# Reordered accumulation passes and finer-grained waits for the first tile's main matmuls on the tensor engine

A Trainium2 kernel in raw Bass, reviewed for correctness before it was run.

## The reference

~~~python
import numpy as np
import jax
import jax.numpy as jnp
def _softmax(x, axis=-1):
    return jax.nn.softmax(x, axis=axis)
def _gelu(x):
    return jax.nn.gelu(x, approximate=True)
def _silu(x):
    return jax.nn.silu(x)
def _sigmoid(x):
    return jax.nn.sigmoid(x)
def _layernorm(x, axis=-1, eps=1e-05):
    m = jnp.mean(x, axis=axis, keepdims=True)
    v = jnp.var(x, axis=axis, keepdims=True)
    return (x - m) / jnp.sqrt(v + eps)
def _scatter_add(tgt, idx, src, axis=0):
    return tgt.at[idx].add(src)
def _segment_sum(src, seg, n):
    return jax.ops.segment_sum(src, seg, n)
kernel_name = 'mk_adaln_ffn_d1_seqx_r8_4db4c5'
def setup_inputs(seed: int=0):
    np.random.seed(seed)
    _w = jnp.asarray
    def _rec_inputs():
        import jax
        import jax.numpy as jnp
        _rk = jax.random.key(seed)
        x = -7.109e-05 + 0.9999 * jax.random.normal(jax.random.fold_in(_rk, 1), (64, 32, 512), jnp.float32)
        _lenS = 32 - jax.random.randint(jax.random.fold_in(_rk, 7), (64,), 0, max(1, 32 // 4) + 1, jnp.int32)
        _lenS2 = 32 - jax.random.randint(jax.random.fold_in(_rk, 8), (64,), 0, max(1, 32 // 4) + 1, jnp.int32)
        itok_B_0_15 = jax.random.randint(jax.random.fold_in(_rk, 11), (64,), 0, 16, jnp.int32)
        return (x, itok_B_0_15)
    x, itok_B_0_15 = _rec_inputs()
    def _L0_cond_setup():
        import jax, jax.numpy as jnp
        import numpy as np
        B, C, T = (64, 32, 512)
        S, D = (16, 32)
        key = jax.random.key(seed)
        k1, k2, k3 = jax.random.split(key, 3)
        x = jax.random.normal(k1, (B, C, T), dtype=jnp.float32)
        condition = jax.random.randint(k2, (B,), 0, S, dtype=jnp.int64)
        bound = float(np.sqrt(6.0 / C))
        weights = jax.random.uniform(k3, (S, C, D), dtype=jnp.float32, minval=-bound, maxval=bound)
        return {'x': x, 'condition': condition, 'weights': weights}
    _L0_cond_all = _L0_cond_setup()
    _L0_cond_in = {k: v for k, v in _L0_cond_all.items() if k in ('weights',)}
    del _L0_cond_all
    def _L0_ffn_setup():
        import jax, jax.numpy as jnp
        import numpy as np
        BATCH, TOK, DIM, OUT = (4, 256, 512, 512)
        E, R, TOP_K = (8, 16, 2)
        SCALING = 16.0 / R
        key = jax.random.key(seed)
        ks = jax.random.split(key, 6)
        return {'x': jax.random.normal(ks[0], (BATCH, TOK, DIM), dtype=jnp.float32), 'W_base': jax.random.normal(ks[1], (OUT, DIM), dtype=jnp.float32) / np.sqrt(DIM), 'b_base': jax.random.normal(ks[2], (OUT,), dtype=jnp.float32) * 0.01, 'W_gate': jax.random.normal(ks[3], (E, DIM), dtype=jnp.float32) * 0.01, 'A': jax.random.normal(ks[4], (E, R, DIM), dtype=jnp.float32) / np.sqrt(DIM), 'B': jax.random.normal(ks[5], (OUT, OUT // OUT * R * 0 + R), dtype=jnp.float32)[None].repeat(E, 0) * 0.0 + jax.random.normal(ks[5], (E, OUT, R), dtype=jnp.float32) * 0.02}
    _L0_ffn_all = _L0_ffn_setup()
    _L0_ffn_in = {k: v for k, v in _L0_ffn_all.items() if k in ('W_base', 'b_base', 'W_gate', 'A', 'B')}
    del _L0_ffn_all
    return {'x': x, 'itok_B_0_15': itok_B_0_15, 'L0_cond_weights': _L0_cond_in['weights'], 'L0_ffn_W_base': _L0_ffn_in['W_base'], 'L0_ffn_b_base': _L0_ffn_in['b_base'], 'L0_ffn_W_gate': _L0_ffn_in['W_gate'], 'L0_ffn_A': _L0_ffn_in['A'], 'L0_ffn_B': _L0_ffn_in['B']}
def reference(x, itok_B_0_15, L0_cond_weights, L0_ffn_W_base, L0_ffn_b_base, L0_ffn_W_gate, L0_ffn_A, L0_ffn_B):
    import jax
    import jax.numpy as jnp
    def _L0_cond_ref(x, condition, weights):
        import jax, jax.numpy as jnp
        import numpy as np
        B, C, T = (64, 32, 512)
        S, D = (16, 32)
        W = weights[condition]
        return jnp.einsum('bct,bcd->bdt', x, W)
    def _L0_ffn_ref(x, W_base, b_base, W_gate, A, B):
        import jax, jax.numpy as jnp
        import numpy as np
        BATCH, TOK, DIM, OUT = (4, 256, 512, 512)
        E, R, TOP_K = (8, 16, 2)
        SCALING = 16.0 / R
        result = jnp.einsum('bnd,od->bno', x, W_base) + b_base
        logits = jnp.einsum('bnd,ed->bne', x, W_gate)
        probs = jax.nn.softmax(logits.astype(jnp.float32), axis=-1)
        top_p, top_i = jax.lax.top_k(probs, TOP_K)
        top_p = top_p / jnp.sum(top_p, axis=-1, keepdims=True)
        top_p = top_p.astype(x.dtype)
        route_w = jnp.sum(jax.nn.one_hot(top_i, E, dtype=x.dtype) * top_p[..., None], axis=-2)
        h = jnp.einsum('bnd,erd->bner', x, A)
        hw = h * route_w[..., None]
        delta = jnp.einsum('bner,eor->bno', hw, B)
        return result + delta * SCALING
    x = x + _L0_ffn_ref(_L0_cond_ref(x, itok_B_0_15, L0_cond_weights), L0_ffn_W_base, L0_ffn_b_base, L0_ffn_W_gate, L0_ffn_A, L0_ffn_B)
    return x
_drawn_inputs = setup_inputs
def setup_inputs(seed=0):
    import zlib
    import numpy as np
    out = dict(_drawn_inputs(seed))
    spreads = {}
    factors = {'L0_ffn_b_base': 8.0}
    for name, (base, spread) in spreads.items():
        noise = np.random.default_rng([zlib.crc32(name.encode()), seed]).standard_normal(out[name].shape)
        drawn = base * np.exp(spread * noise) if base else spread * noise
        out[name] = jnp.asarray(drawn.astype(out[name].dtype))
    for name, factor in factors.items():
        out[name] = (out[name] * factor).astype(out[name].dtype)
    return out
~~~

## The kernel before

This version passed the check below.

~~~python
import concourse.bass as bass
from concourse import mybir
from contextlib import ExitStack
def adaln_ffn_kernel(
    nc: bass.Bass,
    x: bass.AP,
    cond: bass.AP,
    cond_w: bass.AP,
    w_all: bass.AP,
    b_lora: bass.AP,
    bias: bass.AP,
    out: bass.AP,
):
    f32 = mybir.dt.float32
    f32r = mybir.dt.float32r
    i32 = mybir.dt.int32
    u32 = mybir.dt.uint32
    ALU = mybir.AluOpType
    ACT = mybir.ActivationFunctionType
    P = 128
    BATCHES, C, D = x.shape
    Q = P // C
    TILES = BATCHES // Q
    CHUNKS = D // P
    RANKS = b_lora.shape[0]
    E = w_all.shape[1] - D - RANKS
    R = RANKS // E
    OUT = D
    BASE, H, G = OUT // 2, RANKS // 2, E // 2
    HALF = BASE + H
    ALL = 2 * HALF + E
    SIDE = H + E
    PAIRS = TILES // 2
    LAST = TILES - 1
    STEPS = 3 * CHUNKS
    TURN_AT, LORA_AT = 4, 9
    LAST_TURN_AT = 1, 7
    WARM_UP = 14
    x_tiles = x.rearrange("(t q) c n -> t (q c) n", q=Q)
    out_tiles = out.rearrange("(t q) c n -> t (q c) n", q=Q)
    w_chunks = w_all.rearrange("(c p) n -> c p n", p=P)
    ctx = ExitStack()
    with ctx:
        def sb(name, shape, dt=f32):
            return ctx.enter_context(nc.sbuf_tensor(name, shape, dt))
        def ps(name):
            return ctx.enter_context(nc.psum_tensor(name, [P, 512], f32))
        def sem(name):
            return ctx.enter_context(nc.semaphore(name))
        x_in = [sb(f"x_in{i}", [P, D]) for i in range(2)]
        xb_all = sb("xb_all", [P, TILES * D])
        w_raw = sb("w_raw", [P, CHUNKS, ALL])
        w_hi = sb("w_hi", [P, CHUNKS, ALL], f32r)
        w_lo = sb("w_lo", [P, CHUNKS, ALL], f32r)
        b_raw = sb("b_raw", [P, OUT])
        b_hi = sb("b_hi", [P, OUT], f32r)
        b_lo = sb("b_lo", [P, OUT], f32r)
        bias_sb = sb("bias_sb", [P, OUT])
        warm = sb("warm", [P, 512], mybir.dt.bfloat16)
        ident = sb("ident", [P, P])
        diag_mask = sb("diag_mask", [P, Q, C])
        channel = sb("channel", [P, 1], i32)
        expert_ids = sb("expert_ids", [P, E])
        cond_sb = sb("cond_sb", [P, TILES], i32)
        row_ids = sb("row_ids", [P, TILES], i32)
        row_now = [sb(f"row_now{i}", [P, 1], i32) for i in range(2)]
        mixw = [sb(f"mixw{i}", [P, C]) for i in range(2)]
        mix = [sb(f"mix{i}", [P, Q, C]) for i in range(2)]
        y_hi = [sb(f"y_hi{i}", [P, D], f32r) for i in range(2)]
        y_lo = [sb(f"y_lo{i}", [P, D], f32r) for i in range(2)]
        hw = [sb(f"hw{i}", [P, RANKS]) for i in range(2)]
        hwT_hi = [sb(f"hwT_hi{i}", [P, P], f32r) for i in range(2)]
        hwT_lo = [sb(f"hwT_lo{i}", [P, P], f32r) for i in range(2)]
        top = sb("top", [P, 8])
        top_ids = sb("top_ids", [P, 8], u32)
        one_hot = sb("one_hot", [P, 2, E])
        second = sb("second", [P, 1])
        total = sb("total", [P, 1])
        weight = sb("weight", [P, 1])
        route = sb("route", [P, E])
        y_ps = [ps(f"y_ps{i}") for i in range(2)]
        main_ps = [ctx.enter_context(nc.psum_tensor(f"main_ps{i}", [P, 2, 512], f32)) for i in range(2)]
        hwT_ps = [ps(f"hwT_ps{i}") for i in range(2)]
        x_landed = [sem(f"x_landed{i}") for i in range(2)]
        cond_landed = sem("cond_landed")
        w_landed = [sem(f"w_landed{c}") for c in range(CHUNKS)]
        b_landed = sem("b_landed")
        bias_landed = sem("bias_landed")
        mixw_landed = [sem(f"mixw_landed{i}") for i in range(2)]
        warm_ready = sem("warm_ready")
        channel_ready = sem("channel_ready")
        cleared = sem("cleared")
        mask_ready = sem("mask_ready")
        experts_ready = sem("experts_ready")
        ident_ready = sem("ident_ready")
        rows_ready = sem("rows_ready")
        row_staged = sem("row_staged")
        mix_ready = sem("mix_ready")
        xb_ready = sem("xb_ready")
        w_hi_ready = sem("w_hi_ready")
        w_lo_ready = sem("w_lo_ready")
        b_hi_ready = sem("b_hi_ready")
        b_lo_ready = sem("b_lo_ready")
        first_y_done = sem("first_y_done")
        first_y_hi_ready = sem("first_y_hi_ready")
        first_y_lo_ready = sem("first_y_lo_ready")
        y_done = sem("y_done")
        y_hi_ready = sem("y_hi_ready")
        y_lo_ready = sem("y_lo_ready")
        main_done = sem("main_done")
        top_ready = sem("top_ready")
        ids_ready = sem("ids_ready")
        one_hot_ready = sem("one_hot_ready")
        second_ready = sem("second_ready")
        total_ready = sem("total_ready")
        weight_ready = sem("weight_ready")
        hw_ready = sem("hw_ready")
        hwT_done = sem("hwT_done")
        hwT_hi_ready = sem("hwT_hi_ready")
        hwT_lo_ready = sem("hwT_lo_ready")
        base_done = sem("base_done")
        result_ready = sem("result_ready")
        stored = sem("stored")
        def cols(buf, t):
            return buf[:, bass.ds(t * D, D)]
        def over_tiles(eng, step):
            for slot in range(2):
                step(slot, slot, 0)
            with eng.Fori(1, PAIRS - 1) as pair:
                for slot in range(2):
                    step(pair * 2 + slot, slot, pair)
            for slot in range(2):
                step(TILES - 2 + slot, slot, PAIRS - 1)
        def known(t):
            return isinstance(t, int)
        def held(eng, value):
            return value if known(value) else eng.to_reg(value)
        def at_least(t, n):
            return t >= n if known(t) else True
        def exists(t, ahead):
            return t + ahead < TILES if known(t) else True
        def first_halves():
            for h, bank in enumerate((y_ps[0], hwT_ps[0])):
                f = slice(h * D // 2, (h + 1) * D // 2)
                yield bank[:, 0:D // 2], y_hi[0][:, f], y_lo[0][:, f]
        block = ctx.enter_context(nc.Block())
        @block.sync
        def _(sp):
            def load_x(t, slot, pair):
                if at_least(t, 2):
                    sp.wait_ge(y_done, t - 1)
                    sp.wait_ge(xb_ready, t - 1)
                sp.dma_start(x_in[slot][:, :], x_tiles[t, :, :]).then_inc(x_landed[slot], 16)
            def load_w(c):
                sp.dma_start(w_raw[:, c, :], w_chunks[c, :, :]).then_inc(w_landed[c], 16)
            def store(t, slot, pair):
                sp.wait_ge(result_ready, t + 1)
                sp.dma_start(out_tiles[t, :, :], cols(xb_all, t)).then_inc(stored, 16)
            sp.dma_start(cond_sb[:, :], cond).then_inc(cond_landed, 16)
            load_x(0, 0, 0)
            load_w(0)
            sp.wait_ge(rows_ready, 1)
            load_w(1)
            load_x(1, 1, 0)
            load_w(2)
            sp.dma_start(bias_sb[:, :], bias.to_broadcast([P, OUT])).then_inc(bias_landed, 16)
            load_w(3)
            sp.dma_start(b_raw[:, :], b_lora).then_inc(b_landed, 16)
            LEAD = 4
            for t in range(2, LEAD):
                load_x(t, t % 2, t // 2)
            with sp.Fori(0, (TILES - LEAD) // 2) as pair:
                for slot in range(2):
                    load_x(pair * 2 + LEAD + slot, slot, pair + LEAD // 2)
                    store(pair * 2 + slot, slot, pair)
            for t in range(TILES - LEAD, LAST):
                store(t, t % 2, t // 2)
            for half in range(2):
                n = slice(half * BASE, (half + 1) * BASE)
                sp.wait_ge(result_ready, LAST + half + 1)
                sp.dma_start(out_tiles[LAST, :, n], cols(xb_all, LAST)[:, n]).then_inc(stored, 16)
            sp.wait_ge(stored, 16 * (TILES + 1))
        @block.gpsimd
        def _(pool):
            for q in range(Q):
                last = pool.iota(channel[q * C:(q + 1) * C, :], [[0, 1]], base=0, channel_multiplier=1)
            last.then_inc(channel_ready, 1)
            def gather(t, slot):
                if known(t):
                    ids = row_ids[:, t:t + 1]
                    if t >= 2:
                        pool.wait_ge(mix_ready, t - 1)
                else:
                    ids = row_now[slot][:, :]
                    count = held(pool, t - 3)
                    pool.wait_ge(mix_ready, t - 1)
                    pool.tensor_copy(ids, row_ids[:, bass.ds(t, 1)]).then_inc(row_staged, 1)
                    pool.wait_ge(rows_ready, 1)
                    pool.wait_ge(row_staged, count)
                pool.indirect_dma_start(mixw[slot][:, :], None, cond_w,
                                        bass.IndirectOffsetOnAxis(ids, 0))\
                    .then_inc(mixw_landed[slot], 16)
            pool.wait_ge(rows_ready, 1)
            gather(0, 0)
            gather(1, 1)
            pool.memset(diag_mask[:, :, :], 0.0).then_inc(cleared, 1)
            pool.memset(ident[:, :], 0.0).then_inc(cleared, 1)
            pool.wait_ge(cleared, 2)
            for q in range(Q):
                last = pool.memset(diag_mask[q * C:(q + 1) * C, q, :], 1.0)
            last.then_inc(mask_ready, 1)
            pool.wait_ge(mask_ready, 1)
            pool.affine_select(out=ident[:, :], in_=ident[:, :], compare_op=ALU.not_equal, fill=1.0,
                               base=0, pattern=[[-1, P]], channel_multiplier=1).then_inc(ident_ready, 1)
            pool.wait_ge(ident_ready, 1)
            pool.iota(expert_ids[:, :], [[1, E]], base=0, channel_multiplier=0,
                      allow_small_or_imprecise_dtypes=True).then_inc(experts_ready, 1)
            def prepare(t, slot, pair):
                if not at_least(t, 1):
                    pool.wait_ge(bias_landed, 16)
                pool.wait_ge(x_landed[slot], pair * 16 + 16)
                pool.tensor_tensor(cols(xb_all, t), x_in[slot][:, :], bias_sb[:, :], ALU.add)\
                    .then_inc(xb_ready, 1)
                if exists(t, 2):
                    gather(t + 2, slot)
            over_tiles(pool, prepare)
        @block.scalar
        def _(act):
            def split_w(c):
                act.wait_ge(w_landed[c], 16)
                act.activation(w_hi[:, c, :], w_raw[:, c, :], ACT.Copy).then_inc(w_hi_ready, 1)
            def split_y(t, slot):
                act.wait_ge(y_done, t + 1)
                if at_least(t, 2):
                    act.wait_ge(main_done, t - 1)
                act.activation(y_hi[slot][:, :], y_ps[slot][:, :], ACT.Copy).then_inc(y_hi_ready, 1)
            def exp_second(t):
                act.wait_ge(top_ready, t + 1)
                act.activation(second[:, :], top[:, 0:1], ACT.Exp, bias=top[:, 1:2], scale=-1.0)\
                    .then_inc(second_ready, 1)
            def split_hwT(t, slot):
                act.wait_ge(hwT_done, t + 1)
                if at_least(t, 2):
                    act.wait_ge(base_done, t - 1)
                act.activation(hwT_hi[slot][:, :], hwT_ps[slot][:, 0:P], ACT.Copy)\
                    .then_inc(hwT_hi_ready, 1)
            split_w(0)
            split_w(1)
            for (y, hi, _), done, ready in zip(first_halves(), (first_y_done, y_done),
                                               (first_y_hi_ready, y_hi_ready)):
                act.wait_ge(done, 1)
                act.activation(hi, y, ACT.Copy).then_inc(ready, 1)
            split_w(2)
            split_w(3)
            act.wait_ge(b_landed, 16)
            act.activation(b_hi[:, :], b_raw[:, :], ACT.Copy).then_inc(b_hi_ready, 1)
            def step(t, slot, pair):
                if at_least(t, 1):
                    exp_second(t - 1)
                if known(t) and t == LAST:
                    exp_second(LAST)
                if exists(t, 1):
                    split_y(t + 1, 1 - slot)
                if at_least(t, 1):
                    split_hwT(t - 1, 1 - slot)
            over_tiles(act, step)
            split_hwT(LAST, 1)
        @block.vector
        def _(dve):
            dve.memset(warm[:, :], 0.0).then_inc(warm_ready, 1)
            dve.wait_ge(cond_landed, 16)
            dve.wait_ge(channel_ready, 1)
            dve.scalar_tensor_tensor(out=row_ids[:, :], in0=cond_sb[:, :], scalar=float(C),
                                     in1=channel[:, 0:1].to_broadcast([P, TILES]),
                                     op0=ALU.mult, op1=ALU.add).then_inc(rows_ready, 1)
            def select(t, slot, pair):
                dve.wait_ge(mixw_landed[slot], pair * 16 + 16)
                dve.tensor_tensor(mix[slot][:, :, :], mixw[slot][:, :].unsqueeze(1).to_broadcast([P, Q, C]),
                                  diag_mask[:, :, :], ALU.mult).then_inc(mix_ready, 1)
            def low_w(c):
                dve.wait_ge(w_hi_ready, c + 1)
                dve.tensor_tensor(w_lo[:, c, :], w_raw[:, c, :], w_hi[:, c, :].bitcast(f32),
                                  ALU.subtract).then_inc(w_lo_ready, 1)
            def low_y(t, slot):
                dve.wait_ge(y_hi_ready, t + 1)
                dve.tensor_tensor(y_lo[slot][:, :], y_ps[slot][:, :], y_hi[slot][:, :].bitcast(f32),
                                  ALU.subtract).then_inc(y_lo_ready, 1)
            def route_tile(t, slot, h=None, logits=None):
                if h is None:
                    h, logits = main_ps[slot][:, :, BASE:HALF], main_ps[slot][:, 1, HALF:HALF + E]
                count = held(dve, t + 1)
                dve.wait_ge(experts_ready, 1)
                dve.wait_ge(main_done, count)
                dve.max(top[:, :], logits).then_inc(top_ready, 1)
                dve.wait_ge(experts_ready, 1)
                dve.wait_ge(top_ready, count)
                dve.max_index(top_ids[:, :], top[:, :], logits).then_inc(ids_ready, 1)
                dve.wait_ge(ids_ready, t + 1)
                dve.tensor_tensor(one_hot[:, :, :],
                                  expert_ids[:, :].unsqueeze(1).to_broadcast([P, 2, E]),
                                  top_ids[:, 0:2].unsqueeze(2).to_broadcast([P, 2, E]),
                                  ALU.is_equal).then_inc(one_hot_ready, 1)
                dve.wait_ge(second_ready, t + 1)
                dve.tensor_scalar(total[:, :], second[:, :], 1.0, None, ALU.add).then_inc(total_ready, 1)
                dve.wait_ge(one_hot_ready, t + 1)
                if at_least(t, 1):
                    dve.wait_ge(hw_ready, t)
                dve.scalar_tensor_tensor(out=route[:, :], in0=one_hot[:, 1, :], scalar=second[:, 0:1],
                                         in1=one_hot[:, 0, :], op0=ALU.mult, op1=ALU.add)
                dve.wait_ge(total_ready, t + 1)
                dve.reciprocal(weight[:, :], total[:, :]).then_inc(weight_ready, 1)
                dve.wait_ge(weight_ready, t + 1)
                dve.scalar_tensor_tensor(
                    out=hw[slot][:, :].rearrange("p (h e r) -> p h e r", h=2, e=G),
                    in0=h.rearrange("p h (e r) -> p h e r", e=G),
                    scalar=weight[:, 0:1],
                    in1=route[:, :].rearrange("p (h e) -> p h e", h=2).unsqueeze(3).to_broadcast([P, 2, G, R]),
                    op0=ALU.mult, op1=ALU.mult).then_inc(hw_ready, 1)
            def low_hwT(t, slot):
                dve.wait_ge(hwT_hi_ready, t + 1)
                dve.tensor_tensor(hwT_lo[slot][:, :], hwT_ps[slot][:, 0:P], hwT_hi[slot][:, :].bitcast(f32),
                                  ALU.subtract).then_inc(hwT_lo_ready, 1)
            def finish(t, slot):
                dve.wait_ge(base_done, t + 1)
                dve.wait_ge(xb_ready, t + 1)
                tile = cols(xb_all, t).rearrange("p (h n) -> p h n", h=2)
                dve.tensor_tensor(tile, main_ps[slot][:, :, 0:BASE], tile, ALU.add)\
                    .then_inc(result_ready, 1)
            low_w(0)
            dve.wait_ge(mask_ready, 1)
            select(0, 0, 0)
            low_w(1)
            for (y, hi, lo), have, ready in zip(first_halves(), (first_y_hi_ready, y_hi_ready),
                                                (first_y_lo_ready, y_lo_ready)):
                dve.wait_ge(have, 1)
                dve.tensor_tensor(lo, y, hi.bitcast(f32), ALU.subtract).then_inc(ready, 1)
            select(1, 1, 0)
            low_w(2)
            low_w(3)
            dve.wait_ge(b_hi_ready, 1)
            dve.tensor_tensor(b_lo[:, :], b_raw[:, :], b_hi[:, :].bitcast(f32), ALU.subtract)\
                .then_inc(b_lo_ready, 1)
            dve.wait_ge(experts_ready, 1)
            def step(t, slot, pair):
                if at_least(t, 1):
                    route_tile(t - 1, 1 - slot)
                if exists(t, 2):
                    select(t + 2, slot, pair + 1)
                last = known(t) and t == LAST
                if last:
                    side = y_ps[0][:, 0:2 * SIDE].rearrange("p (h n) -> p h n", h=2)
                    route_tile(LAST, 1, side[:, :, 0:H], side[:, 1, H:SIDE])
                if at_least(t, 1):
                    low_hwT(t - 1, 1 - slot)
                if exists(t, 1):
                    low_y(t + 1, 1 - slot)
                if last:
                    low_hwT(LAST, 1)
                if at_least(t, 1):
                    finish(t - 1, 1 - slot)
            over_tiles(dve, step)
            dve.wait_ge(xb_ready, TILES)
            for half in range(2):
                n = slice(half * BASE, (half + 1) * BASE)
                dve.wait_ge(base_done, LAST + half + 1)
                dve.tensor_tensor(cols(xb_all, LAST)[:, n], main_ps[1][:, half, 0:BASE],
                                  cols(xb_all, LAST)[:, n], ALU.add).then_inc(result_ready, 1)
        @block.tensor
        def _(pe):
            def mix_tile(t, slot, pair):
                pe.wait_ge(mix_ready, t + 1)
                pe.wait_ge(x_landed[slot], pair * 16 + 16)
                if at_least(t, 2):
                    pe.wait_ge(y_lo_ready, t - 1)
                for c in range(CHUNKS):
                    f = slice(c * P, (c + 1) * P)
                    dst = y_ps[slot][:, f]
                    if not at_least(t, 1) and c >= CHUNKS // 2:
                        dst = hwT_ps[0][:, (c - CHUNKS // 2) * P:(c - CHUNKS // 2 + 1) * P]
                    last = pe.matmul(dst, x_in[slot][:, f], mix[slot][:, :, :], start=True, stop=True)
                    if not at_least(t, 1) and c == CHUNKS // 2 - 1:
                        last.then_inc(first_y_done, 1)
                last.then_inc(y_done, 1)
            def operands(n, c, slot):
                y, w = ((y_hi, w_hi), (y_hi, w_lo), (y_lo, w_hi))[n]
                return y[slot][:, c * P:(c + 1) * P], w[:, c, :]
            def side_columns(w):
                first = w[:, BASE:BASE + SIDE]
                return bass.AP(first.tensor, first.offset, [first.ap[0], [HALF, 2], [1, SIDE]])
            def main(t, slot, passes):
                for i in passes:
                    c, n = divmod(i, 3)
                    if not at_least(t, 1) and n == 0:
                        pe.wait_ge(w_lo_ready, c + 1)
                        if c == CHUNKS // 2:
                            pe.wait_ge(y_lo_ready, 1)
                    y, w = operands(n, c, slot)
                    for half in range(2):
                        n_cols = HALF + half * E
                        last = pe.matmul(main_ps[slot][:, half, 0:n_cols], y,
                                         w[:, half * HALF:half * HALF + n_cols],
                                         start=i == 0, stop=i == STEPS - 1)
                if i == STEPS - 1:
                    last.then_inc(main_done, 1)
            def turn(t, slot):
                pe.wait_ge(hw_ready, t + 1)
                if at_least(t, 2):
                    pe.wait_ge(hwT_lo_ready, t - 1)
                pe.transpose(hwT_ps[slot][:, 0:P], hw[slot][:, :], ident[:, :]).then_inc(hwT_done, 1)
            def lora(t, slot, by_half=False):
                pe.wait_ge(hwT_lo_ready, t + 1)
                parts = ((hwT_hi, b_hi), (hwT_hi, b_lo), (hwT_lo, b_hi))
                order = [(n, half) for n in range(3) for half in range(2)]
                if by_half:
                    order.sort(key=lambda x: x[1])
                for n, half in order:
                    h, w = parts[n]
                    last = pe.matmul(main_ps[slot][:, half, 0:BASE], h[slot][:, :],
                                     w[:, half * BASE:(half + 1) * BASE],
                                     start=False, stop=n == 2, skip_group_check=True)
                    if (n, half) == order[-1] or by_half and n == 2:
                        last.then_inc(base_done, 1)
            pe.wait_ge(warm_ready, 1)
            for _ in range(WARM_UP):
                pe.matmul(hwT_ps[1][:, :], warm[:, 0:P], warm[:, :], start=True, stop=True)
            mix_tile(0, 0, 0)
            pe.wait_ge(ident_ready, 1)
            def begin(t, slot, pair):
                if not at_least(t, 1):
                    pe.wait_ge(first_y_lo_ready, 1)
                    return
                if exists(t, 1):
                    mix_tile(t + 1, 1 - slot, pair + slot)
                pe.wait_ge(y_lo_ready, t + 1)
                if at_least(t, 2):
                    pe.wait_ge(result_ready, t - 1)
            def step(t, slot, pair):
                if known(t) and t == LAST:
                    return
                begin(t, slot, pair)
                main(t, slot, range(0, TURN_AT))
                if at_least(t, 1):
                    turn(t - 1, 1 - slot)
                else:
                    mix_tile(1, 1, 0)
                main(t, slot, range(TURN_AT, LORA_AT))
                if at_least(t, 1):
                    if not at_least(t, 2):
                        pe.wait_ge(b_lo_ready, 1)
                    lora(t - 1, 1 - slot)
                main(t, slot, range(LORA_AT, STEPS))
            over_tiles(pe, step)
            pe.wait_ge(y_lo_ready, TILES)
            side = y_ps[0][:, 0:2 * SIDE].rearrange("p (h n) -> p h n", h=2)
            for i in range(STEPS):
                y, w = operands(i % 3, i // 3, 1)
                last = pe.matmul(side, y, side_columns(w), start=i == 0, stop=i == STEPS - 1)
            last.then_inc(main_done, 1)
            pe.wait_ge(result_ready, LAST - 1)
            for i in range(STEPS):
                y, w = operands(i % 3, i // 3, 1)
                for half in range(2):
                    pe.matmul(main_ps[1][:, half, 0:BASE], y, w[:, half * HALF:half * HALF + BASE],
                              start=i == 0, stop=i == STEPS - 1)
                if i == LAST_TURN_AT[0]:
                    turn(LAST - 1, 0)
                if i == LAST_TURN_AT[1]:
                    turn(LAST, 1)
                    lora(LAST - 1, 0)
            lora(LAST, 1, by_half=True)
def kernel(**inputs):
    import numpy as np
    import concourse.bacc as bacc
    from concourse import mybir as mb
    from concourse.bass_utils import run_bass_kernel_spmd as run
    batches, channels, features = inputs["x"].shape
    quarter = 128 // channels
    ranks = inputs["L0_ffn_A"].shape[0] * inputs["L0_ffn_A"].shape[1]
    half_out, half_e = features // 2, inputs["L0_ffn_A"].shape[0] // 2
    base, gate = np.asarray(inputs["L0_ffn_W_base"]), np.asarray(inputs["L0_ffn_W_gate"])
    down, up = np.asarray(inputs["L0_ffn_A"]), np.asarray(inputs["L0_ffn_B"])
    columns = []
    for h in range(2):
        experts = slice(h * half_e, (h + 1) * half_e)
        columns += [base[h * half_out:(h + 1) * half_out], down[experts].reshape(-1, features)]
    arrays = {
        "x": inputs["x"],
        "cond": np.repeat(np.asarray(inputs["itok_B_0_15"]).reshape(-1, quarter).T, channels, axis=0),
        "cond_w": inputs["L0_cond_weights"].reshape(-1, channels),
        "w_all": np.concatenate(columns + [gate], axis=0).T,
        "b_lora": up.transpose(0, 2, 1).reshape(ranks, -1),
        "bias": inputs["L0_ffn_b_base"].reshape(1, -1),
    }
    arrays = {name: np.ascontiguousarray(a) for name, a in arrays.items()}
    nc = bacc.Bacc("TRN2", target_bir_lowering=False, num_devices=1)
    args = [nc.dram_tensor(name, a.shape, mb.dt.from_np(a.dtype), kind="ExternalInput").ap()
            for name, a in arrays.items()]
    out = nc.dram_tensor("out", (batches, channels, features), mb.dt.float32, kind="ExternalOutput").ap()
    adaln_ffn_kernel(nc, *args, out)
    r = run(nc, [arrays], core_ids=[0])
    return r.results[0]["out"]
~~~

## The change

The change lets the tensor engine start tile 0's main product earlier. The six passes over the first two chunks are reordered so that those using `y_hi` run first and those using `y_lo` last. The single wait on `first_y_lo_ready` in `begin` is replaced by waits placed at the steps that need each operand. The pass order becomes the explicit lists `ORDER` and `FIRST_ORDER`; all later tiles keep their old order.

~~~diff
--- before.py
+++ after.py
@@ -31,9 +31,11 @@
     ALL = 2 * HALF + E
     SIDE = H + E
     PAIRS = TILES // 2
     LAST = TILES - 1
-    STEPS = 3 * CHUNKS
+    ORDER = [(c, n) for c in range(CHUNKS) for n in range(3)]
+    FIRST_ORDER = [(0, 0), (0, 1), (1, 0), (1, 1), (0, 2), (1, 2)] + ORDER[6:]
+    STEPS = len(ORDER)
     TURN_AT, LORA_AT = 4, 9
     LAST_TURN_AT = 1, 7
     WARM_UP = 14
     x_tiles = x.rearrange("(t q) c n -> t (q c) n", q=Q)
@@ -380,22 +382,29 @@
                     last = pe.matmul(dst, x_in[slot][:, f], mix[slot][:, :, :], start=True, stop=True)
                     if not at_least(t, 1) and c == CHUNKS // 2 - 1:
                         last.then_inc(first_y_done, 1)
                 last.then_inc(y_done, 1)
-            def operands(n, c, slot):
+            def operands(c, n, slot):
                 y, w = ((y_hi, w_hi), (y_hi, w_lo), (y_lo, w_hi))[n]
                 return y[slot][:, c * P:(c + 1) * P], w[:, c, :]
             def side_columns(w):
                 first = w[:, BASE:BASE + SIDE]
                 return bass.AP(first.tensor, first.offset, [first.ap[0], [HALF, 2], [1, SIDE]])
-            def main(t, slot, passes):
-                for i in passes:
-                    c, n = divmod(i, 3)
-                    if not at_least(t, 1) and n == 0:
-                        pe.wait_ge(w_lo_ready, c + 1)
-                        if c == CHUNKS // 2:
+            def main(t, slot, steps):
+                for i in steps:
+                    c, n = (FIRST_ORDER if not at_least(t, 1) else ORDER)[i]
+                    if not at_least(t, 1):
+                        if n == 1:
+                            pe.wait_ge(w_lo_ready, c + 1)
+                        if i == 0:
+                            pe.wait_ge(first_y_hi_ready, 1)
+                            pe.wait_ge(w_hi_ready, 1)
+                        if (c, n) == (0, 2):
+                            pe.wait_ge(first_y_lo_ready, 1)
+                        if (c, n) == (CHUNKS // 2, 0):
+                            pe.wait_ge(w_lo_ready, c + 1)
                             pe.wait_ge(y_lo_ready, 1)
-                    y, w = operands(n, c, slot)
+                    y, w = operands(c, n, slot)
                     for half in range(2):
                         n_cols = HALF + half * E
                         last = pe.matmul(main_ps[slot][:, half, 0:n_cols], y,
                                          w[:, half * HALF:half * HALF + n_cols],
@@ -426,9 +435,8 @@
             mix_tile(0, 0, 0)
             pe.wait_ge(ident_ready, 1)
             def begin(t, slot, pair):
                 if not at_least(t, 1):
-                    pe.wait_ge(first_y_lo_ready, 1)
                     return
                 if exists(t, 1):
                     mix_tile(t + 1, 1 - slot, pair + slot)
                 pe.wait_ge(y_lo_ready, t + 1)
@@ -452,14 +460,14 @@
             over_tiles(pe, step)
             pe.wait_ge(y_lo_ready, TILES)
             side = y_ps[0][:, 0:2 * SIDE].rearrange("p (h n) -> p h n", h=2)
             for i in range(STEPS):
-                y, w = operands(i % 3, i // 3, 1)
+                y, w = operands(*ORDER[i], 1)
                 last = pe.matmul(side, y, side_columns(w), start=i == 0, stop=i == STEPS - 1)
             last.then_inc(main_done, 1)
             pe.wait_ge(result_ready, LAST - 1)
             for i in range(STEPS):
-                y, w = operands(i % 3, i // 3, 1)
+                y, w = operands(*ORDER[i], 1)
                 for half in range(2):
                     pe.matmul(main_ps[1][:, half, 0:BASE], y, w[:, half * HALF:half * HALF + BASE],
                               start=i == 0, stop=i == STEPS - 1)
                 if i == LAST_TURN_AT[0]:
~~~

## The check

The check is the build for the chip, then a run in the instruction-level simulator with its race detector on. The run must end, and the outputs must be finite and agree with the reference within bounds. The ways it can end:

A. it passes
B. a data race: two accesses to the same memory (SBUF, PSUM or DRAM) that nothing orders, a PSUM bank conflict among them
C. a semaphore race: a wait that different increments can meet, or an increment or clear that is not ordered with a wait and can change what the wait sees
D. deadlock or hang: instructions wait on each other for ever, whether the build finds the cycle, the simulator stops, or the run times out
E. NaN or inf turns up in an output or on the way
F. wrong values: finite, but they differ from the reference by more than the check allows
G. a read of memory that was never written or still holds another tile's data, or an access out of bounds
H. the build refuses the kernel: no space, an operand or instruction that the hardware rules do not allow, or a check of the builder such as low-precision accumulation
I. the chip stops the program with an error

## The review, before the run

Numbers: TILES = 16, CHUNKS = 4, HALF = 320, STEPS = 12. `ORDER` equals the old `divmod(i, 3)`. `operands(c, n, slot)` and its three call sites agree, so tiles 1 to 15 and the tail compute the same products in the same order. Only tile 0 differs.

**Order of tile 0.** `FIRST_ORDER` is (0,0) (0,1) (1,0) (1,1) (0,2) (1,2), then `ORDER[6:]` = (2,0) (2,1) (2,2) (3,0) (3,1) (3,2). All twelve pairs occur once. `start` is at i = 0 and `stop` at i = 11, so the accumulation group is intact.

**Each step against its operands:**
- (0,0) needs `y_hi[0]` columns 0–127 and `w_hi` chunk 0. The waits on `first_y_hi_ready` and `w_hi_ready` 1 cover both.
- (0,1) and (1,1) wait for `w_lo_ready` 1 and 2. Safe.
- (1,0) needs `w_hi` chunk 1 and has no wait of its own. ScalarE runs `split_w(1)` before the activation that raises `first_y_hi_ready`, so in-order completion covers it. The passing version already relied on this kind of ordering: the `diag_mask` memsets signal only on the last, and `route` is covered by `weight_ready`.
- (0,2) waits for `first_y_lo_ready`. (1,2) follows it, and `w_hi` 0 and 1 are already ordered. Safe.
- (2,0) waits for `w_lo_ready` 3 and `y_lo_ready` 1. These imply `w_hi_ready` 3 and both halves of `y_hi[0]` and `y_lo[0]`. Safe.
- (2,1) and (2,2) are covered by the same waits.
- (3,0) reads `w_hi[:, 3, :]`, and no branch fires. n is 0, so `if n == 1` is skipped. i is 9. The pair is neither (0, 2) nor `(CHUNKS // 2, 0)`, which is (2,0).

**The doubtful place: (3,0).** The old code ran `pe.wait_ge(w_lo_ready, c + 1)` at n == 0 for every chunk, so chunk 3 waited for 4. Now that wait comes one step later, at (3,1), after both matmuls of (3,0) have been issued.

No earlier wait supplies the order:
- The highest `w_lo_ready` value awaited is 3, which reaches back only to `split_w(2)`.
- `y_lo_ready` 1 reaches the second-half `y_hi` activation, which precedes `split_w(2)` and `split_w(3)` on ScalarE.
- `mix_tile(1, 1, 0)` waits for `mix_ready` 2 and `x_landed[1]`; `select(1)` precedes `low_w(2)` on VectorE.
- `begin` returns at once for t = 0, and `turn` and `lora` are skipped.

The ScalarE write of `w_hi[:, 3, :]`, gated on `w_landed[3]`, is therefore unordered with the TensorE read. The Trainium skill ("Trainium Architecture — The Big Picture") says engines run in parallel and synchronise only through semaphores.

Timing may hide the fault. After `w_hi_ready` 3, VectorE still runs `low_w(2)` and TensorE six matmuls, while ScalarE needs one 648-column copy. The values could come out right if chunk 3 lands in time. A race detector following semaphore edges should still report the pair. If the DMA is late, the read would meet unwritten bytes.

**Other checks:**
- `main_ps[0]` is first used by tile 0; nothing reads it before `main_done` 1.
- `hwT_ps[0]` holds the second half of y. `turn(0, 0)` overwrites it in the next step, after the `y_lo_ready` wait. Safe.
- `y_hi[0]` is rewritten by `split_y(2)` only after `main_done` 1. Safe.
- Semaphores: no increment changed. `w_hi_ready` and `first_y_hi_ready` are raised only by ScalarE, in order, so the new waits are unambiguous.
- Deadlock: the new waits need only ScalarE and VectorE work that does not depend on tile 0's main product.
- Shapes, dtypes and column counts are unchanged. Reordering six fp32 additions is harmless numerically.

The least trusted place is `if n == 1: pe.wait_ge(w_lo_ready, c + 1)` as the only guard for chunk 3.

Chances: A 0.12, B 0.78, C 0.02, D 0.01, E 0.02, F 0.02, G 0.02, H 0.01, I 0.00.

Forecast: B

## The result

The version failed with a data race.

~~~text
RaceCondition: Single-core race (core 0)
READ(w_hi) without proper synchronization with prior op WRITE(w_hi) which is Activation instruction #6, but this READ is only synchronized with Activation instructions through #5.
Prior Instruction I-251 : ACT Activation wait:S[w_landed3]>=16 out=[dt.float32r@w_hi_set+1944:[[2592, 128], [1, 648]]] in=[dt.float32@w_raw_set+1944:[[2592, 128], [1, 648]], 0, 1, 0] func=ActivationFunctionType.Copy  update:S[w_hi_ready]++1
Current Instruction I-584 :  PE Matmult out=[dt.float32@main_ps0_set:[[1024, 128], [1, 320]]] in=[dt.float32r@w_hi_set+1944:[[2592, 128], [1, 320]], dt.float32r@y_hi0_set+384:[[512, 128], [1, 128]]] start_tensor_calc=False stop_tensor_calc=False tile_size=(128, 128) tile_position=(0, 0) 
~~~

## The repair

A later version passed the same check. Against the failing version:

~~~diff
--- before.py
+++ after.py
@@ -393,15 +393,15 @@
                 for i in steps:
                     c, n = (FIRST_ORDER if not at_least(t, 1) else ORDER)[i]
                     if not at_least(t, 1):
+                        if n == 0:
+                            pe.wait_ge(w_hi_ready, c + 1)
                         if n == 1:
                             pe.wait_ge(w_lo_ready, c + 1)
                         if i == 0:
                             pe.wait_ge(first_y_hi_ready, 1)
-                            pe.wait_ge(w_hi_ready, 1)
                         if (c, n) == (0, 2):
                             pe.wait_ge(first_y_lo_ready, 1)
                         if (c, n) == (CHUNKS // 2, 0):
-                            pe.wait_ge(w_lo_ready, c + 1)
                             pe.wait_ge(y_lo_ready, 1)
                     y, w = operands(c, n, slot)
                     for half in range(2):
~~~

## Which parts matter

Each of these was run through the same check:

- only the part of the repair at lines 396 to 396 (from `if n == 1:`) of the failing version: passed the check
- only the part of the repair at lines 400 to 400 (from `pe.wait_ge(w_hi_ready, 1)`) of the failing version: failed with a data race, as before
- only the part of the repair at lines 404 to 404 (from `pe.wait_ge(w_lo_ready, c + 1)`) of the failing version: failed with a data race, as before

## Why

The fault is where the first tile's waits ended up in `main`. The old code waited at each chunk's first step: `if not at_least(t, 1) and n == 0: pe.wait_ge(w_lo_ready, c + 1)`. Because `low_w(c)` itself waits for `w_hi_ready, c + 1`, that one wait ordered both `w_hi` and `w_lo` of chunk c.

The change moved the wait to `if n == 1:` and added special cases at i = 0, (0, 2) and `(CHUNKS // 2, 0)`. The other steps that read only high parts, (1, 0) and (3, 0), were left to whatever earlier waits implied. For (3, 0), which is i = 9, no branch fires.

The message fits this exactly. `ALL` is 648, so offset 1944 is 3 × 648, the start of chunk 3 in `w_hi`. The other operand, `y_hi0_set+384`, is chunk 3 of `y_hi[0]`. The output has 320 columns at the start of `main_ps0_set`, which is half 0. So the read is the first matmul of (3, 0).

ScalarE's first activations, in code order, are:
1. `split_w(0)`
2. `split_w(1)`
3. the first-half `y_hi` copy
4. the second-half `y_hi` copy
5. `split_w(2)`
6. `split_w(3)`

Before (3, 0), TensorE's furthest-reaching wait is `w_lo_ready` at 3, at (2, 0) and again at (2, 1). It leads back through `low_w(2)` to activation 5, hence "only synchronized with Activation instructions through #5". The write is activation 6, gated on `w_landed[3]`. The wait for `w_lo_ready` at 4 comes at (3, 1), after both reads of (3, 0). `y_lo_ready` at 1 reaches only activation 4.

The repair adds `if n == 0: pe.wait_ge(w_hi_ready, c + 1)`. At (3, 0) this waits for `w_hi_ready` at 4, which `split_w(3)` itself raises. This part alone passed. It is a cure: the read now follows the completion of the write. It also gives (1, 0) its own wait, where the failing version leaned on ScalarE's order through `first_y_hi_ready`. The tool raised nothing on that step before stopping at (3, 0).

The two deletions have no part in the cure, and each alone still failed with a data race. Once the new wait is in, `pe.wait_ge(w_hi_ready, 1)` at i = 0 duplicates the case c = 0. The wait for `w_lo_ready` at (2, 0) is stricter than a step that reads `w_hi` and `y_hi` needs; (2, 1) waits for `w_lo` itself. Deleting it lets (2, 0) start before `low_w(2)` ends.

That last deletion leans on the added wait. By itself it leaves (2, 0) with no wait on `split_w(2)`, so by the code the unordered read would begin one chunk earlier. The message of that run is not printed, so which pair it named is not settled. Nor is it settled whether the failing version's values would have been right, since the race ended the run.

## On a chip

It could do harm on a chip: engines run in parallel and synchronise only through semaphores (Trainium skill, "Trainium Architecture — The Big Picture"), so TensorE could read chunk 3 of `w_hi` before ScalarE has written it. That would put silently wrong numbers into tile 0's base, LoRA and gate columns. By the code only (3, 0) of tile 0 is exposed; whether the copy ever loses depends on timing that no run here shows.

## The review in hindsight

The review named the pair the tool reported and chose the right letter. The deciding step was listing every (c, n) of `FIRST_ORDER` and running each branch of `main` against it: "(3,0) reads `w_hi[:, 3, :]`, and no branch fires."

It then closed the escape routes by asking how far each earlier wait reaches along ScalarE: "The highest `w_lo_ready` value awaited is 3, which reaches back only to `split_w(2)`." That is the tool's "through #5" in other words. The same method cleared (1,0), where ScalarE's order does supply the missing wait, and the tool raised nothing there before it stopped at (3,0).

It also kept timing apart from ordering, noting that the values might come out right while the pair stays unordered. No real flaw shows in the argument.

## What to carry to other kernels

When a wait on a derived buffer is moved later, list what else that wait was ordering: here `w_lo_ready` also stood for `w_hi_ready`, and step (3, 0), which reads `w_hi` but not `w_lo`, lost its guard. After reordering passes, run every step, the last chunk included, through the conditions and name the wait that covers each operand. A wait keyed to the operand actually read, such as `w_hi_ready, c + 1` at every n == 0, was enough to pass here, where special cases for chosen steps missed one.
